# A change to a kernel

A Trainium2 kernel in raw Bass. Each change is traced through the code before it is run; then its result is given, and at the end why.

## The inputs

From the reference program:

~~~python
kernel_name = 'mk_macaron_d1_jaxref_r2_a18db4'
~~~

The reference program's inputs, by name, type and shape:

~~~text
L0_attn_x: float32 [8, 1024, 512]
L0_attn_Wq: float32 [256, 512]
L0_attn_Wk: float32 [256, 512]
L0_attn_Wv: float32 [512, 512]
L0_attn_Wog: float32 [512, 512]
L0_attn_Wi: float32 [8, 512]
L0_attn_bi: float32 [8]
L0_attn_Wf: float32 [8, 512]
L0_attn_bf: float32 [8]
L0_attn_ln_w: float32 [512]
L0_attn_ln_b: float32 [512]
L0_attn_Wout: float32 [512, 512]
L0_ffn_U1: float32 [512, 128]
L0_ffn_V1: float32 [128, 2048]
L0_ffn_b1: float32 [2048]
L0_ffn_U2: float32 [2048, 128]
L0_ffn_V2: float32 [128, 512]
L0_ffn_b2: float32 [512]
~~~

## The kernel

This version passes the check below. Parts that the changes do not touch are left out, as marked.

~~~python
from contextlib import ExitStack
import concourse.bass as bass
from concourse import mybir
P = 128
F32 = mybir.dt.float32
F32R = mybir.dt.float32r
ALU = mybir.AluOpType
ACT = mybir.ActivationFunctionType
LN_EPS = 1e-5
CELL_EPS = 1e-6
CAP = 15.0
class At:
    def __init__(self, pair, offset):
        self.pair, self.offset = pair, offset
    def __add__(self, k):
        return At(self.pair, self.offset + k)
    @property
    def parity(self):
        return self.offset % 2
    def count(self, per_step, more=0):
        return self.pair * (2 * per_step) + (self.offset * per_step + more)
    def turn(self):
        return self.pair + self.offset // 2
def as_f32(ap):
    return ap.bitcast(F32)
def ffn_phase(nc, name, x_in, x_out, weights):
    T, D = x_in.shape
    TOK = 512
    TILES = TOK // P
    KD = D // P
    FT = weights["V1"].shape[1] // P
    NB = T // TOK
# ... lines 33 to 42 stand in the diff
    with ExitStack() as ctx:
        def sb(label, shape, dt=F32):
            return ctx.enter_context(nc.sbuf_tensor(f"{name}_{label}", shape, dt))
        def sem(label):
            return ctx.enter_context(nc.semaphore(f"{name}_{label}"))
        x_ld = sb("x_ld", [P, 2, TILES, D])
        xb = sb("xb", [P, 2, TILES, D])
        xn = sb("xn", [P, TILES, D])
        xt_hi = sb("xt_hi", [P, KD, TOK], F32R)
        xt_lo = sb("xt_lo", [P, KD, TOK], F32R)
# ... lines 53 to 61 left out
        to_bank = [ctx.enter_context(nc.psum_tensor(f"{name}_to{i}", [P, 512], F32)) for i in range(2)]
        p_bank = ctx.enter_context(nc.psum_tensor(f"{name}_pb", [P, TOK], F32))
        q_bank = ctx.enter_context(nc.psum_tensor(f"{name}_qb", [P, TOK], F32))
# ... lines 65 to 67 left out
        xn_done, xb_done = sem("xn_done"), sem("xb_done")
        turned, xt_hi_done, xt_lo_done = sem("turned"), sem("xt_hi_done"), sem("xt_lo_done")
        p_done, p_hi_done, p_lo_done = sem("p_done"), sem("p_hi_done"), sem("p_lo_done")
        h_done, gelu_done, h_hi_done, h_lo_done = sem("h_done"), sem("gelu_done"), sem("h_hi_done"), sem("h_lo_done")
        h_used, q_hi_done, q_lo_done = sem("h_used"), sem("q_hi_done"), sem("q_lo_done")
        o_done, y_done, stored = sem("o_done"), sem("y_done"), sem("stored")
# ... lines 74 to 79 left out
        def steps(eng, front, step):
            front(At(0, 0))
            step(At(0, 0), True, True, True)
            with eng.Fori(0, NB // 2 - 2) as pair:
                for u in (1, 2):
                    step(At(pair, u), False, True, True)
            step(At(0, NB - 3), False, True, True)
            step(At(0, NB - 2), False, True, False)
            step(At(0, NB - 1), False, False, False)
        @block.sync
        def _(sp):
            def load(n):
                sp.dma_start(x_ld[:, n.parity], src_of(n, src)).then_inc(loaded[n.parity], 16)
# ... lines 93 to 112 stand in the diff
            def front(n, first=False):
                pool.wait_ge(stats_done, n.count(TILES, TILES))
                nc.gpsimd.tensor_tensor(veps[:, :], mv[:, :, 1], weights["ln_eps"][:, 0:TILES], ALU.add).then_inc(veps_done, 1)
                pool.wait_ge(veps_done, n.count(1, 1))
                nc.gpsimd.tensor_tensor(rstd[:, :], veps[:, :], minus_half[:, 0:TILES], ALU.pow).then_inc(rstd_done, 1)
                if not first:
                    pool.wait_ge(y_done, (n + -1).count(TILES))
                for j in range(TILES):
                    nc.gpsimd.tensor_tensor(xb[:, n.parity, j], x_ld[:, n.parity, j], b2_half[:, :], ALU.add)\
                        .then_inc(xb_done, 1)
# ... lines 123 to 128 left out
        def _(act):
            def turn(n, k):
                act.wait_ge(turned, n.count(KD, k + 1))
                nc.scalar.activation(xt_hi[:, k], to_bank[k % 2][:, :], ACT.Copy).then_inc(xt_hi_done, 1)
# ... lines 133 to 144 left out
            def step(n, first, ahead, stats_ahead):
# ... lines 146 to 164 left out
        def _(dve):
# ... lines 166 to 177 left out
            def turn(n, k):
                dve.wait_ge(xt_hi_done, n.count(KD, k + 1))
                nc.vector.tensor_tensor(xt_lo[:, k], to_bank[k % 2][:, :], as_f32(xt_hi[:, k]), ALU.subtract)\
                    .then_inc(xt_lo_done, 1)
# ... lines 182 to 184 left out
            def residual(n, j):
                if j == 0:
                    dve.wait_ge(xb_done, n.count(TILES, TILES))
                    dve.wait_ge(stored, n.count(16))
                dve.wait_ge(o_done, n.count(TILES, j + 1))
                nc.vector.tensor_tensor(y_out[:, j], to_bank[j % 2][:, :], xb[:, n.parity, j], ALU.add)\
                    .then_inc(y_done, 1)
            def front(n):
# ... lines 193 to 202 left out
                for i, k in enumerate(MATRICES):
                    dve.wait_ge(w_rounded, i + 1)
                    nc.vector.scalar_tensor_tensor(w[k][1][:, :], weights[k][:, :], 0.5 if k == "V2" else 1.0,
                                                   as_f32(w[k][0][:, :]), ALU.mult, ALU.subtract).then_inc(w_split, 1)
# ... lines 207 to 210 left out
            def step(n, first, ahead, stats_ahead):
                for j in range(FT):
                    moments_of = STATS_AT.index(j - 1) if stats_ahead and j - 1 in STATS_AT else None
                    if moments_of is not None:
                        dve.wait_ge(stats_raw, (n + 2).count(TILES, moments_of + 1))
                    dve.wait_ge(h_hi_done, n.count(FT, j + 1))
                    nc.vector.tensor_tensor(h_lo[:, j % RING], h[:, j % RING], as_f32(h_hi[:, j % RING]), ALU.subtract)\
                        .then_inc(h_lo_done, 1)
                    if moments_of is not None:
                        tile_moments(moments_of)
                    if stats_ahead and j in STATS_AT:
                        tile_stats(n + 2, STATS_AT.index(j))
                    if ahead and 0 <= j - NORM_AT < TILES:
# ... lines 224 to 231 stand in the diff
                dve.wait_ge(q_hi_done, n.count(1, 1))
                nc.vector.tensor_tensor(q_lo[:, :], q_bank[:, :], as_f32(q_hi[:, :]), ALU.subtract).then_inc(q_lo_done, 1)
                if not ahead:
                    for j in range(TILES):
                        residual(n, j)
            steps(dve, front, step)
        @block.tensor
        def _(pe):
# ... lines 240 to 243 left out
            def turn(n, k, first=False):
                if k == 0:
                    pe.wait_ge(xn_done, n.count(TILES, TILES))
                    if not first:
                        pe.wait_ge(y_done, (n + -1).count(TILES))
                if k >= 2:
                    pe.wait_ge(xt_lo_done, n.count(KD, k - 1))
                for j in range(TILES):
                    last = nc.tensor.transpose(to_bank[k % 2][:, j * P:(j + 1) * P], xn[:, j, k * P:(k + 1) * P], ident[:, :])
                last.then_inc(turned, 1)
            def p_product(n):
                pe.wait_ge(p_lo_done, n.count(1))
                for k in range(KD):
                    pe.wait_ge(xt_lo_done, n.count(KD, k + 1))
                    last = product(p_bank[:, :], u1_hi[:, k * P:(k + 1) * P], u1_lo[:, k * P:(k + 1) * P],
# ... lines 259 to 268 left out
            def q_product(n, j):
# ... lines 270 to 273 left out
                last = product(q_bank[:, :], u2_hi[:, r], u2_lo[:, r], h_hi[:, j % RING], h_lo[:, j % RING],
                               j == 0, j == FT - 1)
                last.then_inc(h_used, 1)
            def o_product(n, j, behind_turn):
                if j == 0:
                    pe.wait_ge(q_lo_done, n.count(1, 1))
                if j < 2 and behind_turn:
                    pe.wait_ge(xt_lo_done, (n + 1).count(KD, KD - 1 + j))
                else:
                    pe.wait_ge(y_done, n.count(TILES, j - 1))
                t = slice(j * P, (j + 1) * P)
                product(to_bank[j % 2][:, :], q_hi[:, t], q_lo[:, t], v2_hi[:, :], v2_lo[:, :], True, True)\
                    .then_inc(o_done, 1)
            def front(n):
                for k in range(KD):
                    turn(n, k, first=True)
                pe.wait_ge(w_split, 1)
                p_product(n)
                pe.wait_ge(w_split, len(MATRICES))
            def step(n, first, ahead, stats_ahead):
                for j in range(FT + LAG):
                    if j < FT:
# ... lines 296 to 303 stand in the diff
                        turn(n + 1, TURN_AT.index(j))
                if not ahead:
                    for j in range(TILES):
                        o_product(n, j, False)
            steps(pe, front, step)
def mlstm_phase(nc, x_in, x_out, seq, weights):
    T, D = x_in.shape
    H = 8
    DK, DV = 32, D // H
    DV1 = DV + 1
    C = P
    TOK = 2 * C
    KD = D // P
    G = 2
    HG = H // G
    NS = T // TOK
    GATES = 40
    ROWS = 72
# ... lines 322 to 325 left out
    with ExitStack() as ctx:
# ... lines 327 to 342 left out
        xt_hi, xt_lo = sb("xt_hi", [P, KD, TOK], F32R), sb("xt_lo", [P, KD, TOK], F32R)
# ... lines 344 to 349 left out
        v1 = sb("v1", [P, 2, 2, H, DV1])
        og = sb("og", [P, D])
# ... lines 352 to 362 left out
        state_bd = sb("state_bd", [P, G, HG, DV1])
        den, rden = sb("den", [P, G, HG]), sb("rden", [P, G, HG])
        h, ho = sb("h", [P, D]), sb("ho", [P, D])
        h_stats, h_mv, h_veps, h_rstd = sb("h_stats", [P, 6]), sb("h_mv", [P, 2]), sb("h_veps", [P, 1]), sb("h_rstd", [P, 1])
        hot_hi, hot_lo = sb("hot_hi", [P, KD, C], F32R), sb("hot_lo", [P, KD, C], F32R)
        keep_m, keep_c = sb("keep_m", [H, 1]), sb("keep_c", [P, 1])
        wb = [psum(f"wb{i}", [P, 512]) for i in range(2)]
        gb = psum("gb", [P, 512])
# ... lines 371 to 380 stand in the diff
        ln_loaded = [sem("ln_loaded0"), sem("ln_loaded1")]
        CHAIN = 14
        MADE = 9
        sel_head, sel_part, mask, head_mask = (weights[k] for k in ("sel_head", "sel_part", "mask", "head_mask"))
# ... lines 385 to 398 left out
        def _(sp):
# ... lines 400 to 405 left out
            def step(n, res, ln):
                if ln:
                    sp.wait_ge(S["turned"], (n + 1).count(2, 2))
                    load_ln(n + 3)
                sp.wait_ge(S["y_done"], n.count(2, 2))
                sp.dma_start(part(n, dst), y_out[:, :, :]).then_inc(S["stored"], 16)
                if res:
                    load_res(n + 1)
# ... lines 414 to 425 left out
        def _(pool):
# ... lines 427 to 444 left out
            def spread(n, c):
                if c == 1 and n.parity == 1:
                    pool.wait_ge(S["keep_c_done"], n.turn() + 1)
                for g in range(G):
                    pool.wait_ge(S["c_done"], n.count(4, 2 * c + g + 1))
                    nc.gpsimd.tensor_tensor(state_bd[:, g], state[:, g].unsqueeze(1).broadcast_to([P, HG, DV1]),
                                            head_mask[:, :].unsqueeze(2).broadcast_to([P, HG, DV1]), ALU.mult)\
                        .then_inc(S["bd_done"], 1)
            def h_rstd_of(n, c):
                pool.wait_ge(S["h_stats_done"], n.count(2, c + 1))
                nc.gpsimd.tensor_tensor(h_veps[:, :], h_mv[:, 1:2], weights["cell_eps"][:, 0:1], ALU.add).then_inc(S["h_veps_done"], 1)
                pool.wait_ge(S["h_veps_done"], n.count(2, c + 1))
                nc.gpsimd.tensor_tensor(h_rstd[:, :], h_veps[:, :], minus_half[:, 0:1], ALU.pow).then_inc(S["h_rstd_done"], 1)
            def front(n):
                x_rstd(At(0, 0))
                x_rstd(At(0, 1))
# ... lines 461 to 463 left out
            def step(n, ahead, ln_ahead):
                if ln_ahead:
                    x_rstd(n + 2)
                spread(n, 0)
# ... lines 468 to 475 stand in the diff
        @block.scalar
        def _(act):
            for k in ("gate", "qk", "vo", "out"):
                act.wait_ge(weights["cell_loaded"][k], 16)
                nc.scalar.activation(w[k][0][:, :], staged[:, offsets[k]:offsets[k] + sizes[k]], ACT.Copy)\
                    .then_inc(S["w_rounded"], 1)
# ... lines 482 to 488 stand in the diff
                for i, r in enumerate((0, 32)):
                    nc.scalar.activation(gate[:, i], gb[r:r + H, 0:TOK], ACT.Tanh, bias=weights["gate_bias"][r:r + H, :],
                                         scale=1.0 / CAP).then_inc(S["tanh_done"], 1)
            def q_evac(n):
                act.wait_ge(S["q_mm"], n.count(1, 1))
                nc.scalar.activation(q_s[:, :], wb[0][:, :], ACT.Copy, scale=QK_SCALE).then_inc(S["q_done"], 1)
            def q_spread(n):
                act.wait_ge(S["q_done"], n.count(1, 1))
                act.wait_ge(S["s_done"], n.count(4))
                for j in range(HG):
                    nc.scalar.activation(q_bd[:, :, :, j], q_s[:, :, :].rearrange("p g (c t) -> p g c t", c=2), ACT.Copy,
                                         scale=head_mask[:, j:j + 1]).then_inc(S["q_bd_done"], 1)
            def k_evac(n):
                act.wait_ge(S["k_mm"], n.count(1, 1))
                nc.scalar.activation(k_t[:, n.parity], wb[1][:, :], ACT.Copy).then_inc(S["k_done"], 1)
            def v_evac(n, c):
                act.wait_ge(S["v_mm"], n.count(2, c + 1))
                nc.scalar.activation(v1[:, n.parity, c, :, 0:DV], wb[c][:, :].rearrange("p (h e) -> p h e", e=DV), ACT.Copy)\
                    .then_inc(S["v_done"], 1)
# ... lines 508 to 514 stand in the diff
                act.wait_ge(S["cols_done"], n.count(1, 1))
                nc.scalar.activation(e_last[:, :, :], cols[:, n.parity, :, 64:72], ACT.Exp).then_inc(S["e_cols_done"], 1)
                nc.scalar.activation(e_m[:, n.parity], cols[:, n.parity, :, 32:40], ACT.Exp, scale=-1.0).then_inc(S["e_cols_done"], 1)
            def e_d_evac(n):
                act.wait_ge(S["exp_d_mm"], n.count(1, 1))
                nc.scalar.activation(e_d[:, n.parity], wb[0][:, :], ACT.Exp).then_inc(S["e_d_done"], 1)
            def decay_weights(n, g):
                act.wait_ge(S["e_done"], n.count(4, 2 * g + 2))
                nc.scalar.activation(wt[:, g], wt[:, g], ACT.Exp).then_inc(S["wt_done"], 1)
            def hot_evac(n, c):
                act.wait_ge(S["hot_mm"], n.count(2, c + 1))
                nc.scalar.activation(hot_hi[:, :, :], wb[c][:, :], ACT.Copy).then_inc(S["hot_hi_done"], 1)
            def front(n):
                act.wait_ge(S["made"], MADE)
                turn(n)
                gate_tanh(n)
                q_evac(n)
                k_evac(n)
                v_evac(n, 0)
                e_cols(n)
                og_evac(n, 0)
                e_d_evac(n)
# ... lines 537 to 562 stand in the diff
            def x_stats(n):
                dve.wait_ge(ln_loaded[n.parity], (n.turn() + 1) * 16)
                for j in range(2):
                    nc.vector.bn_stats(stats[:, j], x_ln[:, n.parity, j]).then_inc(S["stats_raw"], 1)
                dve.wait_ge(S["stats_raw"], n.count(2, 2))
            def x_moments(n):
                for j in range(2):
                    nc.vector.bn_aggr(mv[:, j], stats[:, j]).then_inc(S["stats_done"], 1)
            def x_norm(n):
                dve.wait_ge(S["rstd_done"], n.count(1, 1))
                for j in range(2):
                    nc.vector.tensor_scalar(x_ln[:, n.parity, j], x_ln[:, n.parity, j], mv[:, j, 0:1], rstd[:, j:j + 1],
                                            ALU.subtract, ALU.mult).then_inc(S["xn_done"], 1)
            def turn(n):
# ... lines 577 to 583 stand in the diff
                def link(ins):
                    links[0] += 1
                    ins.then_inc(S["chain"], 1)
                    dve.wait_ge(S["chain"], n.count(CHAIN, links[0]))
                f, i, m, m_prev = gate[:, 0], gate[:, 1], m_run[:, 1:TOK + 1], m_run[:, 0:TOK]
                dve.wait_ge(S["tanh_done"], n.count(2, 2))
                link(nc.vector.tensor_scalar(gate[:, :, :], gate[:, :, :], CAP, None, ALU.mult))
                if n.parity == 0:
                    link(nc.vector.tensor_scalar(m_run[:, 0:1], m_run[:, TOK:TOK + 1], keep_m[:, 0:1], None, ALU.mult))
                    nc.vector.tensor_scalar(keep_m[:, :], keep_m[:, :], -1.0, 1.0, ALU.mult, ALU.add).then_inc(S["keep_m_done"], 1)
                    dve.wait_ge(S["keep_m_done"], n.turn() + 1)
# ... lines 595 to 605 left out
                for c in range(2):
                    t = slice(c * C, (c + 1) * C)
                    last = (c + 1) * C - 1
# ... lines 609 to 624 left out
            def q_decayed(n):
                dve.wait_ge(S["e_d_done"], n.count(1, 1))
                dve.wait_ge(S["q_done"], n.count(1, 1))
                nc.vector.tensor_tensor(q_d[:, n.parity], q_s[:, :], e_d[:, n.parity], ALU.mult).then_inc(S["q_d_done"], 1)
            def exponents(n, g):
                dve.wait_ge(S["d_bc_done"], n.count(2, g + 1))
                dve.wait_ge(S["cols_done"], n.count(1, 1))
                for c in range(2):
                    for j in range(HG):
                        r = g * HG + j
                        last = nc.vector.scalar_tensor_tensor(wt[:, g, c, j * C:(j + 1) * C], d_bc[:, j, c * C:(c + 1) * C],
                                                              cols[:, n.parity, c, r:r + 1], mask[:, :], ALU.add, ALU.min)
                    last.then_inc(S["e_done"], 1)
            def attend(n, c, g):
                dve.wait_ge(S["wt_done"], n.count(2, g + 1))
                dve.wait_ge(S["s_done"], n.count(4, 2 * c + g + 1))
                nc.vector.tensor_tensor(a[:, g], s_b[:, :], wt[:, g, c], ALU.mult).then_inc(S["a_done"], 1)
            def normalise(n, c):
                dve.wait_ge(S["n_done"], n.count(2, c + 1))
# ... lines 644 to 646 left out
                nc.vector.scalar_tensor_tensor(den[:, :, :], qn, -1.0, e_m[:, n.parity, c].rearrange("p (g h) -> p g h", g=G),
                                               ALU.mult, ALU.max).then_inc(S["den_step"], 1)
                dve.wait_ge(S["den_step"], n.count(8, 4 * c + 1))
                nc.vector.tensor_tensor(den[:, :, :], qn, den[:, :, :], ALU.max).then_inc(S["den_step"], 1)
                dve.wait_ge(S["den_step"], n.count(8, 4 * c + 2))
                nc.vector.tensor_scalar(den[:, :, :], den[:, :, :], CELL_EPS, None, ALU.add).then_inc(S["den_step"], 1)
                dve.wait_ge(S["den_step"], n.count(8, 4 * c + 3))
                nc.vector.reciprocal(rden[:, :, :], den[:, :, :]).then_inc(S["den_step"], 1)
                dve.wait_ge(S["den_step"], n.count(8, 4 * c + 4))
                nc.vector.tensor_tensor(h[:, :].rearrange("p (g h e) -> p g h e", g=G, e=DV), num[:, :, :, 0:DV],
# ... lines 657 to 667 stand in the diff
                    dve.wait_ge(S["keep_c_turned"], n.turn() + 1)
                    nc.vector.tensor_scalar(state[:, :, :], state[:, :, :], keep_c[:, 0:1], None, ALU.mult).then_inc(S["keep_c_done"], 1)
            def h_statistics(n, c):
                dve.wait_ge(S["h_done"], n.count(2, c + 1))
                nc.vector.bn_stats(h_stats[:, :], h[:, :]).then_inc(S["h_stats_raw"], 1)
                dve.wait_ge(S["h_stats_raw"], n.count(2, c + 1))
            def h_moments():
                nc.vector.bn_aggr(h_mv[:, :], h_stats[:, :]).then_inc(S["h_stats_done"], 1)
            def gated(n, c):
                dve.wait_ge(S["h_rstd_done"], n.count(2, c + 1))
                nc.vector.tensor_scalar(h[:, :], h[:, :], h_mv[:, 0:1], h_rstd[:, 0:1], ALU.subtract, ALU.mult)\
                    .then_inc(S["h_norm_done"], 1)
                dve.wait_ge(S["h_norm_done"], n.count(2, c + 1))
                dve.wait_ge(S["ogw_done"], n.count(4, 2 * c + 2))
                nc.vector.tensor_tensor(h[:, :], h[:, :], ogw[:, n.parity, c], ALU.mult).then_inc(S["h_scaled_done"], 1)
                dve.wait_ge(S["h_scaled_done"], n.count(2, c + 1))
                nc.vector.tensor_tensor(ho[:, :], h[:, :], ogb[:, n.parity, c], ALU.add).then_inc(S["ho_done"], 1)
# ... lines 685 to 688 left out
            def residual(n, c):
                if c == 0:
                    dve.wait_ge(S["res_loaded"], n.count(16, 16))
                    dve.wait_ge(S["stored"], n.count(16))
                dve.wait_ge(S["y_mm"], n.count(2, c + 1))
                nc.vector.tensor_tensor(y_out[:, c], wb[c][:, :], x_res[:, c], ALU.add).then_inc(S["y_done"], 1)
            def front(n):
# ... lines 696 to 700 left out
                for i, k in enumerate(("gate", "qk", "vo", "out")):
                    dve.wait_ge(S["w_rounded"], i + 1)
                    nc.vector.tensor_tensor(w[k][1][:, :], staged[:, offsets[k]:offsets[k] + sizes[k]], as_f32(w[k][0][:, :]),
                                            ALU.subtract).then_inc(S["w_split"], 1)
                    if k == "gate":
                        turn(n)
                        dve.wait_ge(S["made"], MADE)
                        gate_chain(n)
                        x_norm(At(0, 1))
# ... lines 710 to 750 stand in the diff
        @block.tensor
        def _(pe):
            def product(out, pairs):
                for i, (w_hi, w_lo, m_hi, m_lo) in enumerate(pairs):
                    nc.tensor.matmul(out, w_hi, m_hi, start=(i == 0), stop=False)
# ... lines 756 to 772 stand in the diff
                pe.wait_ge(S["xt_lo_done"], n.count(2, 2))
                pe.wait_ge(S["cols_done"], n.count(1))
                cols_of = [slice(k * GATES, (k + 1) * GATES) for k in range(KD)]
                product(gb[0:GATES, 0:TOK], [(w["gate"][0][:, s], w["gate"][1][:, s], xt_hi[:, k], xt_lo[:, k])
                                             for k, s in enumerate(cols_of)]).then_inc(S["gates_done"], 1)
            def qk_part(bank, n, base):
                for g in range(G):
                    at = [slice(k * 2 * G * P + base + g * P, k * 2 * G * P + base + (g + 1) * P) for k in range(KD)]
                    last = product(bank[:, g * TOK:(g + 1) * TOK],
                                   [(w["qk"][0][:, s], w["qk"][1][:, s], xt_hi[:, k], xt_lo[:, k]) for k, s in enumerate(at)])
                return last
            def q_proj(n):
                qk_part(wb[0], n, 0).then_inc(S["q_mm"], 1)
            def k_proj(n):
                qk_part(wb[1], n, G * P).then_inc(S["k_mm"], 1)
            def vo_part(bank, c, base):
                t = slice(c * C, (c + 1) * C)
                at = [slice(k * 2 * D + base, k * 2 * D + base + D) for k in range(KD)]
                return product(bank[:, :], [(xt_hi[:, k, t], xt_lo[:, k, t], w["vo"][0][:, s], w["vo"][1][:, s])
                                            for k, s in enumerate(at)])
# ... lines 793 to 799 stand in the diff
                    last = nc.tensor.transpose(gb[:, 256 + c * ROWS:256 + (c + 1) * ROWS], rows[0:ROWS, c * C:(c + 1) * C],
                                               ident[0:ROWS, 0:ROWS])
                last.then_inc(S["rows_turned"], 1)
            def turn_k(n):
                pe.wait_ge(S["k_done"], n.count(1, 1))
                pe.wait_ge(S["v_done"], n.count(2, 1))
                for c in range(2):
                    for g in range(G):
                        last = nc.tensor.transpose(wb[0][:, c * 256 + g * P:c * 256 + (g + 1) * P],
                                                   k_t[:, n.parity, g, c * C:(c + 1) * C], ident[:, :])
                last.then_inc(S["kt_mm"], 1)
            def spread_d(n):
                pe.wait_ge(S["k_w_done"], n.count(2, 2))
                for g in range(G):
                    last = nc.tensor.matmul(wb[0][:, g * TOK:(g + 1) * TOK], sel_part[:, g * P:(g + 1) * P],
                                            d_split[:, n.parity], start=True, stop=True)
                last.then_inc(S["exp_d_mm"], 1)
            def broadcast_d(n, g):
                pe.wait_ge(S["e_done"], n.count(4, 2 * g))
                for j in range(HG):
                    r = g * HG + j
                    last = nc.tensor.matmul(d_bc[:, j], sel_head[:, r * P:(r + 1) * P], d_split[:, n.parity], start=True, stop=True)
                last.then_inc(S["d_bc_done"], 1)
            def scores(n, c, g):
                pe.wait_ge(S["a_done"], n.count(4, 2 * c + g))
                pe.wait_ge(S["q_bd_done"], n.count(HG, HG))
                last = nc.tensor.matmul(s_b[:, :], k_t[:, n.parity, g, c * C:(c + 1) * C],
                                        q_bd[:, g, c].rearrange("p h t -> p (h t)"), start=True, stop=True)
                last.then_inc(S["s_done"], 1)
            def numerator(n, c):
                pe.wait_ge(S["h_done"], n.count(2, c))
                pe.wait_ge(S["q_d_done"], n.count(1, 1))
                for g in range(G):
                    pe.wait_ge(S["bd_done"], n.count(4, 2 * c))
                    nc.tensor.matmul(n_b[:, g, 0:HG * DV1], q_d[:, n.parity, g, c * C:(c + 1) * C],
# ... lines 835 to 851 stand in the diff
                    last = nc.tensor.transpose(wb[c][:, k * P:(k + 1) * P], ho[:, k * P:(k + 1) * P], ident[:, :])
                last.then_inc(S["hot_mm"], 1)
            def out_proj(n, c):
                pe.wait_ge(S["hot_lo_done"], n.count(2, c + 1))
# ... lines 856 to 862 stand in the diff
                q_proj(n)
                k_proj(n)
                pe.wait_ge(S["q_done"], n.count(1, 1))
                v_proj(n, 0)
                turn_rows(n)
                turn_k(n)
                og_proj(n, 0)
# ... lines 870 to 930 stand in the diff
                   ident, mask, sel_head, sel_part, head_mask, out):
    Bs, seq, D = x.shape
    x0 = x.rearrange("b s d -> (b s) d")
    y = out.rearrange("b s d -> (b s) d")
    x1 = nc.dram_tensor("x_after_ffn1", [Bs * seq, D], F32, kind="Internal").ap()
    x2 = nc.dram_tensor("x_after_cell", [Bs * seq, D], F32, kind="Internal").ap()
# ... lines 937 to 1001 left out
def kernel(**inputs):
# ... lines 1003 to 1007 left out
    D = x.shape[2]
# ... lines 1009 to 1049 left out
~~~

## The check

Each version is built for the chip and then run in the instruction-level simulator with its race detector on. The run must end, and the outputs must be finite and agree with the reference within bounds. A version can fail by a data race, a semaphore race, a deadlock, NaN or inf, wrong values, a read of memory that it has not written, or a refusal by the build. The simulator fills memory that was never written with NaN and refuses most reads of bytes that still belong to an earlier tile.

## Change 1, to the kernel above

~~~diff
--- before.py
+++ after.py
@@ -33,10 +33,10 @@
     RING = 4
     LAG = 3
     NORM_AT = 5
-    TURN_AT = (11, 12, 14, 15)
-    STATS_AT = (9, 10, 11, 14)
+    TURN_AT = (10, 12, 13, 15)
+    STATS_AT = (9, 10, 11, 13)
     P_BEFORE = 14
-    O_AT = 1
+    O_AT = (1, 2, 4, 6)
     assert NB % 2 == 0 and NB >= 6 and FT == 16 and KD == 4
     src = x_in.rearrange("(n p j) d -> n p j d", p=P, j=TILES)
     dst = x_out.rearrange("(n p j) d -> n p j d", p=P, j=TILES)
@@ -93,20 +93,23 @@
             def src_of(n, view):
                 i = n.pair * 2 + n.offset
                 return view[bass.ds(i, 1)].rearrange("a p j d -> (a p) j d")
-            def step(n, ahead):
-                if ahead:
-                    sp.wait_ge(xn_done, n.count(TILES, TILES))
-                    sp.wait_ge(xb_done, n.count(TILES, TILES))
-                    load(n + 2)
+            def load_behind(n):
+                sp.wait_ge(xn_done, n.count(TILES, TILES))
+                sp.wait_ge(xb_done, n.count(TILES, TILES))
+                load(n + 2)
+            def store(n):
                 sp.wait_ge(y_done, n.count(TILES, TILES))
                 sp.dma_start(src_of(n, dst), y_out[:, :, :]).then_inc(stored, 16)
             load(At(0, 0))
             load(At(0, 1))
-            with sp.Fori(0, NB // 2 - 1) as pair:
+            load_behind(At(0, 0))
+            load_behind(At(0, 1))
+            with sp.Fori(0, NB // 2 - 2) as pair:
                 for u in range(2):
-                    step(At(pair, u), True)
-            step(At(0, NB - 2), False)
-            step(At(0, NB - 1), False)
+                    store(At(pair, u))
+                    load_behind(At(pair, u + 2))
+            for n in range(NB - 4, NB):
+                store(At(0, n))
             sp.wait_ge(stored, 16 * NB)
         @block.gpsimd
         def _(pool):
@@ -224,8 +227,8 @@
                         tile_norm(n + 1, j - NORM_AT)
                     if ahead and j - 1 in TURN_AT:
                         turn(n + 1, TURN_AT.index(j - 1))
-                    if not first and 0 <= j - O_AT < TILES:
-                        residual(n + -1, j - O_AT)
+                    if not first and j in O_AT:
+                        residual(n + -1, O_AT.index(j))
                 if ahead:
                     turn(n + 1, KD - 1)
                     p_evac(n + 1)
@@ -296,8 +299,8 @@
                         h_product(n, j)
                     if ahead and j - LAG == P_BEFORE:
                         p_product(n + 1)
-                    if not first and 0 <= j - O_AT < TILES:
-                        o_product(n + -1, j - O_AT, True)
+                    if not first and j in O_AT:
+                        o_product(n + -1, O_AT.index(j), True)
                     if j >= LAG:
                         q_product(n, j - LAG)
                     if ahead and j in TURN_AT:
@@ -371,10 +374,14 @@
         d_bc = psum("d_bc", [P, HG, TOK])
         s_b = psum("s_b", [P, 512])
         n_b = psum("n_b", [P, G, 512])
+        og_bank = (wb[1], s_b)
+        new_part = slice(HG * DV1, HG * DV1 + DV1)
+        def xt_bank(b):
+            return d_bc[:, 2 * b:2 * b + 2].rearrange("p h t -> p (h t)")
         names = """w_rounded w_split made stats_raw stats_done veps_done rstd_done xn_done turned xt_hi_done xt_lo_done
             gates_done tanh_done chain keep_m_done rows_turned cols_done e_cols_done exp_d_mm e_d_done
             q_mm q_done k_mm k_done v_mm v_done og_mm og_tanh_done og_done ogw_done kt_mm k_w_done q_d_done
-            d_bc_done e_done wt_done s_done a_done n_done den_step h_done c_mm c_done keep_c_done keep_c_turned bd_done
+            d_bc_done e_done wt_done s_done a_done n_done den_step h_done c_done keep_c_done keep_c_turned bd_done
             h_stats_raw h_stats_done h_veps_done h_rstd_done h_norm_done h_scaled_done ho_done
             hot_mm hot_hi_done hot_lo_done y_mm y_done stored res_loaded q_bd_done"""
         S = {k: sem(k) for k in names.split()}
@@ -468,8 +475,8 @@
                 h_rstd_of(n, 0)
                 if ahead:
                     out_gate(n + 1, 0)
+                h_rstd_of(n, 1)
                 spread(n, 1)
-                h_rstd_of(n, 1)
                 if ahead:
                     out_gate(n + 1, 1)
             steps(pool, front, step)
@@ -482,7 +489,7 @@
             def turn(n):
                 for b in range(2):
                     act.wait_ge(S["turned"], n.count(2, b + 1))
-                    nc.scalar.activation(xt_hi[:, 2 * b:2 * b + 2], wb[b][:, :], ACT.Copy).then_inc(S["xt_hi_done"], 1)
+                    nc.scalar.activation(xt_hi[:, 2 * b:2 * b + 2], xt_bank(b), ACT.Copy).then_inc(S["xt_hi_done"], 1)
             def gate_tanh(n):
                 act.wait_ge(S["gates_done"], n.count(1, 1))
                 act.wait_ge(S["chain"], n.count(CHAIN))
@@ -508,7 +515,7 @@
             def og_evac(n, c):
                 act.wait_ge(S["og_mm"], n.count(2, c + 1))
                 act.wait_ge(S["ogw_done"], n.count(4, 2 * c))
-                nc.scalar.activation(og[:, :], wb[1 - c][:, :], ACT.Tanh, scale=0.5).then_inc(S["og_tanh_done"], 1)
+                nc.scalar.activation(og[:, :], og_bank[c][:, :], ACT.Tanh, scale=0.5).then_inc(S["og_tanh_done"], 1)
                 act.wait_ge(S["og_tanh_done"], n.count(2, c + 1))
                 nc.scalar.activation(og[:, :], og[:, :], ACT.Copy, scale=0.5, bias=0.5).then_inc(S["og_done"], 1)
             def e_cols(n):
@@ -537,26 +544,29 @@
                 q_spread(n)
                 v_evac(n, 1)
                 og_evac(n, 1)
+                turn(n + 1)
+                gate_tanh(n + 1)
             def step(n, ahead, ln_ahead):
                 decay_weights(n, 0)
                 if ahead:
-                    turn(n + 1)
-                    gate_tanh(n + 1)
+                    q_evac(n + 1)
                 decay_weights(n, 1)
                 if ahead:
-                    q_evac(n + 1)
                     k_evac(n + 1)
                     v_evac(n + 1, 0)
                     e_cols(n + 1)
                     og_evac(n + 1, 0)
                     e_d_evac(n + 1)
+                    v_evac(n + 1, 1)
+                    q_spread(n + 1)
                 hot_evac(n, 0)
                 if ahead:
-                    q_spread(n + 1)
-                    v_evac(n + 1, 1)
+                    og_evac(n + 1, 1)
+                if ln_ahead:
+                    turn(n + 2)
                 hot_evac(n, 1)
-                if ahead:
-                    og_evac(n + 1, 1)
+                if ln_ahead:
+                    gate_tanh(n + 2)
             steps(act, front, step)
         @block.vector
         def _(dve):
@@ -577,7 +587,7 @@
                 for b in range(2):
                     dve.wait_ge(S["xt_hi_done"], n.count(2, b + 1))
                     ks = slice(2 * b, 2 * b + 2)
-                    nc.vector.tensor_tensor(xt_lo[:, ks], wb[b][:, :], as_f32(xt_hi[:, ks]), ALU.subtract)\
+                    nc.vector.tensor_tensor(xt_lo[:, ks], xt_bank(b), as_f32(xt_hi[:, ks]), ALU.subtract)\
                         .then_inc(S["xt_lo_done"], 1)
             def gate_chain(n):
                 links = [0]
@@ -657,11 +667,10 @@
                                         rden[:, :, :].unsqueeze(3).broadcast_to([P, G, HG, DV]), ALU.mult)\
                     .then_inc(S["h_done"], 1)
             def update_state(n, c):
-                dve.wait_ge(S["c_mm"], n.count(2, c + 1))
                 for g in range(G):
                     last = (c + 1) * C - 1
                     nc.vector.scalar_tensor_tensor(state[:, g], state[:, g], e_d[:, n.parity, g, last:last + 1],
-                                                   wb[1][:, g * DV1:(g + 1) * DV1], ALU.mult, ALU.add).then_inc(S["c_done"], 1)
+                                                   n_b[:, g, new_part], ALU.mult, ALU.add).then_inc(S["c_done"], 1)
                 if c == 1 and n.parity == 1:
                     dve.wait_ge(S["c_done"], n.count(4, 4))
                     nc.vector.tensor_scalar(keep_c[:, :], keep_c[:, :], -1.0, 1.0, ALU.mult, ALU.add).then_inc(S["keep_c_turned"], 1)
@@ -710,41 +719,42 @@
                 cols_evac(n)
                 k_weighted(n)
                 q_decayed(n)
+                turn(n + 1)
             def step(n, ahead, ln_ahead):
                 exponents(n, 0)
-                if ahead:
-                    turn(n + 1)
                 exponents(n, 1)
                 attend(n, 0, 0)
-                if ahead:
-                    gate_chain(n + 1)
+                if ln_ahead:
+                    x_stats(n + 2)
                 attend(n, 0, 1)
                 if ln_ahead:
-                    x_stats(n + 2)
+                    x_moments(n + 2)
+                if ahead:
+                    gate_chain(n + 1)
                 normalise(n, 0)
-                if ln_ahead:
-                    x_moments(n + 2)
                 update_state(n, 0)
+                attend(n, 1, 0)
                 if ahead:
                     cols_evac(n + 1)
                 h_statistics(n, 0)
                 if ahead:
                     k_weighted(n + 1)
                 h_moments()
-                attend(n, 1, 0)
+                attend(n, 1, 1)
+                gated(n, 0)
                 if ln_ahead:
                     x_norm(n + 2)
-                gated(n, 0)
-                attend(n, 1, 1)
                 normalise(n, 1)
+                h_statistics(n, 1)
                 update_state(n, 1)
-                h_statistics(n, 1)
+                h_moments()
                 hot_evac(n, 0)
-                h_moments()
+                if ahead:
+                    q_decayed(n + 1)
                 gated(n, 1)
+                if ln_ahead:
+                    turn(n + 2)
                 residual(n, 0)
-                if ahead:
-                    q_decayed(n + 1)
                 hot_evac(n, 1)
                 residual(n, 1)
             steps(dve, front, step)
@@ -756,17 +766,12 @@
                     nc.tensor.matmul(out, w_lo, m_hi, start=False, stop=False)
                     last = nc.tensor.matmul(out, w_hi, m_lo, start=False, stop=(i == len(pairs) - 1))
                 return last
-            def turn(n, first=False):
+            def turn(n):
                 pe.wait_ge(S["xn_done"], n.count(2, 2))
                 for b in range(2):
-                    if not first:
-                        if b == 0:
-                            pe.wait_ge(S["og_tanh_done"], n.count(2))
-                        else:
-                            pe.wait_ge(S["y_done"], (n + -1).count(2))
                     for k in (2 * b, 2 * b + 1):
                         for j in range(2):
-                            last = nc.tensor.transpose(wb[b][:, (k % 2) * TOK + j * P:(k % 2) * TOK + (j + 1) * P],
+                            last = nc.tensor.transpose(d_bc[:, k, j * P:(j + 1) * P],
                                                        x_ln[:, n.parity, j, k * P:(k + 1) * P], ident[:, :])
                     last.then_inc(S["turned"], 1)
             def gates(n):
@@ -793,7 +798,7 @@
             def v_proj(n, c):
                 vo_part(wb[c], c, 0).then_inc(S["v_mm"], 1)
             def og_proj(n, c):
-                vo_part(wb[1 - c], c, D).then_inc(S["og_mm"], 1)
+                vo_part(og_bank[c], c, D).then_inc(S["og_mm"], 1)
             def turn_rows(n):
                 pe.wait_ge(S["chain"], n.count(CHAIN, CHAIN))
                 for c in range(2):
@@ -835,17 +840,16 @@
                                      state_bd[:, g].rearrange("p h e -> p (h e)"), start=True, stop=False)
                     pe.wait_ge(S["a_done"], n.count(4, 2 * c + g + 1))
                     for j in range(HG):
-                        last = nc.tensor.matmul(n_b[:, g, j * DV1:(j + 1) * DV1], a[:, g, j * C:(j + 1) * C],
-                                                v1[:, n.parity, c, g * HG + j], start=False, stop=(j == HG - 1))
-                last.then_inc(S["n_done"], 1)
+                        nc.tensor.matmul(n_b[:, g, j * DV1:(j + 1) * DV1], a[:, g, j * C:(j + 1) * C],
+                                         v1[:, n.parity, c, g * HG + j], start=False, stop=(j == HG - 1))
             def state_product(n, c):
                 for g in range(G):
                     for j in range(HG):
                         r = g * HG + j
-                        last = nc.tensor.matmul(wb[1][j * DK:(j + 1) * DK, g * DV1:(g + 1) * DV1],
+                        last = nc.tensor.matmul(n_b[j * DK:(j + 1) * DK, g, new_part],
                                                 k_w[:, n.parity, c, r * DK:(r + 1) * DK], v1[:, n.parity, c, r],
                                                 start=True, stop=True)
-                last.then_inc(S["c_mm"], 1)
+                last.then_inc(S["n_done"], 1)
             def turn_h(n, c):
                 pe.wait_ge(S["ho_done"], n.count(2, c + 1))
                 for k in range(KD):
@@ -856,7 +860,7 @@
                 product(wb[c][:, :], [(hot_hi[:, k], hot_lo[:, k], w["out"][0][:, k * D:(k + 1) * D], w["out"][1][:, k * D:(k + 1) * D])
                                       for k in range(KD)]).then_inc(S["y_mm"], 1)
             def front(n):
-                turn(n, first=True)
+                turn(n)
                 pe.wait_ge(S["w_split"], 1)
                 gates(n)
                 pe.wait_ge(S["w_split"], 3)
@@ -870,61 +874,63 @@
                 spread_d(n)
                 pe.wait_ge(S["og_tanh_done"], n.count(2, 1))
                 v_proj(n, 1)
-                pe.wait_ge(S["e_d_done"], n.count(1, 1))
                 og_proj(n, 1)
+                turn(n + 1)
+                gates(n + 1)
                 pe.wait_ge(S["w_split"], 4)
+                pe.wait_ge(S["e_d_done"], 1)
+                pe.wait_ge(S["v_done"], 2)
             def step(n, ahead, ln_ahead):
                 f = n + 1
+                if ahead:
+                    pe.wait_ge(S["xt_lo_done"], f.count(2, 2))
                 broadcast_d(n, 0)
                 if ahead:
-                    turn(f)
-                    gates(f)
+                    if n.offset:
+                        pe.wait_ge(S["y_done"], n.count(2, -1))
+                    q_proj(f)
                 broadcast_d(n, 1)
-                if ahead:
-                    q_proj(f)
+                pe.wait_ge(S["og_tanh_done"], n.count(2, 2))
                 scores(n, 0, 0)
                 if ahead:
+                    pe.wait_ge(S["y_done"], n.count(2))
                     k_proj(f)
                 scores(n, 0, 1)
                 if ahead:
                     pe.wait_ge(S["q_done"], f.count(1, 1))
                     v_proj(f, 0)
                 numerator(n, 0)
-                if ahead:
+                state_product(n, 0)
+                scores(n, 1, 0)
+                if ahead:
+                    turn_rows(f)
+                    turn_k(f)
                     pe.wait_ge(S["k_done"], f.count(1, 1))
+                    og_proj(f, 0)
+                scores(n, 1, 1)
+                if ahead:
+                    spread_d(f)
+                    pe.wait_ge(S["og_tanh_done"], f.count(2, 1))
+                    v_proj(f, 1)
+                numerator(n, 1)
+                state_product(n, 1)
+                if ahead:
+                    pe.wait_ge(S["e_d_done"], f.count(1, 1))
+                else:
+                    pe.wait_ge(S["y_done"], n.count(2, -1))
+                turn_h(n, 0)
+                if ln_ahead:
+                    turn(n + 2)
+                if ahead:
+                    og_proj(f, 1)
+                out_proj(n, 0)
+                if ahead:
+                    pe.wait_ge(S["v_done"], f.count(2, 2))
                 else:
                     pe.wait_ge(S["y_done"], n.count(2))
-                state_product(n, 0)
-                if ahead:
-                    turn_rows(f)
-                    turn_k(f)
-                    pe.wait_ge(S["c_done"], n.count(4, 2))
-                    og_proj(f, 0)
-                scores(n, 1, 0)
-                if ahead:
-                    spread_d(f)
-                scores(n, 1, 1)
-                numerator(n, 1)
-                if ahead:
-                    pe.wait_ge(S["og_tanh_done"], f.count(2, 1))
-                else:
-                    pe.wait_ge(S["c_done"], n.count(4, 2))
-                state_product(n, 1)
-                if ahead:
-                    pe.wait_ge(S["e_d_done"], f.count(1, 1))
-                else:
-                    pe.wait_ge(S["og_tanh_done"], n.count(2, 2))
-                turn_h(n, 0)
-                pe.wait_ge(S["c_done"], n.count(4, 4))
-                if ahead:
-                    v_proj(f, 1)
-                out_proj(n, 0)
-                if ahead:
-                    pe.wait_ge(S["v_done"], f.count(2, 2))
                 turn_h(n, 1)
-                if ahead:
-                    pe.wait_ge(S["y_done"], n.count(2, 1))
-                    og_proj(f, 1)
+                if ln_ahead:
+                    gates(n + 2)
                 out_proj(n, 1)
             steps(pe, front, step)
 def macaron_kernel(nc, x, wqk, wvo, wgate, wout, gate_bias, ln_w, ln_b, u1, v1, b1, u2, v2, b2,
~~~

### Trace

1. The hunks, in order.
- FFN constants: `TURN_AT` (10,12,13,15), `STATS_AT` (9,10,11,13), `O_AT` (1,2,4,6). These touch `to_bank`, `mv`, `turned`, `y_done`.
- FFN sync: the loads into `x_ld` now run further ahead of the stores. Touches `loaded`, `stored`.
- FFN DVE and PE: `residual` and `o_product` fire at `O_AT`.
- mLSTM names: `og_bank = (wb[1], s_b)`, `new_part` = columns 260:325 of `n_b`, `xt_bank` = halves of `d_bc`, and `c_mm` is dropped.
- Pool: `h_rstd_of(n,1)` comes before `spread(n,1)`.
- ACT and DVE: `turn` reads `d_bc`, `og_evac` reads `og_bank`, `update_state` reads `n_b` without a wait, steps are reordered.
- PE: `turn` writes `d_bc` without its `og_tanh_done` and `y_done` waits, `state_product` writes `n_b` and posts `n_done`, the step is reordered.

2. FFN `to_bank`. Tile j uses bank j%2. `o_product` j=2 and j=3 wait `y_done` n.count(4, j-1), which covers the earlier tile on the same bank. `turn(n+1,0)` at j=10 waits `(n + -1).count(TILES)` of its argument, which is 4n, so all residuals of block n-1 (last at j=6) are done. DVE turns fall at j=11, 13, 14 and after the loop. PE turn k=2 at j=13 needs `xt_lo_done` k=0, posted at DVE j=11. k=3 at j=15 needs k=1, posted at DVE j=13. Neither closes a cycle. `xn_done` for n+1 comes at DVE j=5..8, before 10. Stats at j=9,10,11,13 get their moments at 10,11,12,14, after the norms that read `mv`.

3. FFN sync. Loads are 0, 1, 2, 3, then u+4 up to pair NB/2-3, u=1, which is block NB-1. Stores are 0..NB-5 in the loop, then four more, NB in all. In steady state SP runs store(n), then waits for `xb_done` of n+2, loads n+4, then runs store(n+1). Pool's `xb` of n+2 needs `y_done` 4(n+1), already met by store(n). Its stats come in DVE step n. `xn_done` of n+2 comes at step n+1, j=8. residual(n+1,0) at step n+2 needs `stored` 16(n+1), which is store(n), already issued. At the start `load_behind(1)` needs DVE step 0 only, which has no store dependency. Store n+1 waits on `y_done`, which waits on `stored` of n, so one store is in flight at a time.

4. `update_state` without `c_mm`. DVE runs `normalise(n,c)` just before, with `dve.wait_ge(S["n_done"], n.count(2, c + 1))`. `n_done` now rides the last matmul of `state_product`. The Trainium skill (PSUM — Partial Sum Buffer) states that matmuls complete in program order, so both products are covered. The `start=True` in `state_product` clears bits of the bank after the numerator group is finished. It leaves data alone, and DVE reads data. Columns 260..324 fit the 512 of one bank.

5. The reverse hazard: does PE's write to bank `n_b[:, g]` wait for `update_state`'s read of it? Before the change that read was of `wb[1]`, guarded by `c_done` waits on PE, and those are all removed. What is left in `numerator` is `pe.wait_ge(S["bd_done"], n.count(4, 2 * c))`, the same for both g, plus `h_done`, `q_d_done` and `a_done`.
- numerator(n,1): `bd_done` ≥ 4n+2 means both spreads of chunk 0 are done, each after `c_done` 4n+g+1. So update_state(n,0) is complete for both groups. Closed.
- numerator(n+1,0): `bd_done` ≥ 4(n+1) means spread(n,1) is done for both g, so `c_done` 4n+4 is met.
The count is read from the printed kernel: 2*c with four increments a step. For n=0, c=0 it is 0, and the first `state_bd` comes from lines left out. `h_done` n.count(2,c) covers the previous `normalise` reads. The bank is safe.

6. `d_bc` as a turn target. PE `turn(n+2)` writes `d_bc` after numerator(n,1), which waited on `a_done`. That increment follows `wt_done` (ACT), which follows `e_done` 2g+2, so both `exponents(n,g)` reads are complete. Next, broadcast_d(n+1,0) overwrites it. Step n+1 opens with `xt_lo_done` f.count(2,2), f=n+2, when `ahead`. `xt_lo` follows `xt_hi_done`, so the ACT reads are covered too. In the last step `ahead` is false and no turn precedes it, provided `ln_ahead` was false in the step before. `steps` is left out, but the loads imply n+2 < NS. In `front`, turn(1) overwrites turn(0) after gates(0) waited `xt_lo_done` 2. Each `xt_bank(b)` is 2×256 fp32, one bank, so PE writing b=1 beside ACT reading b=0 does not collide.

7. `xt_hi` and `xt_lo` overwrite. In step n PE issues `turn(n + 2)`, then `og_proj(f, 1)`. `vo_part` reads `xt_hi[:, k, t]` and `xt_lo[:, k, t]` of block f=n+1 as the stationary operand. ACT's `turn(n + 2)` writes `xt_hi[:, 2b:2b+2]` after `act.wait_ge(S["turned"], ...)`. Just before it ACT runs `og_evac(n + 1, 1)`, which waits `og_mm` f.count(2,2), posted by the last matmul of `og_proj(f,1)`. So ACT's write follows that product. DVE's `xt_lo` write waits `xt_hi_done`. Closed in the step. In `front` the PE order is og_proj(0,1), turn(1), and ACT runs og_evac(0,1) first.

8. `s_b` as gate bank. og_proj(f,1) writes `s_b` after numerator(n,1) waited `a_done` 4n+4, the last `attend` read. scores(n,0,0) follows `pe.wait_ge(S["og_tanh_done"], n.count(2, 2))`. Closed.

9. `wb[0]` in step n. q_proj(f) waits `y_done` 2n-1, which is residual(n-1,0). For n=0 `front` waited `e_d_done` 1. `n.offset` is nonzero in later steps if `steps` follows the FFN pattern, and those lines are left out. v_proj(f,0) waits `q_done`, but DVE and `q_spread` read `q_s`, not the bank. turn_k waits `v_done`, spread_d waits `k_w_done`, turn_h(n,0) waits `e_d_done`, out_proj waits `hot_lo_done`.
`wb[1]`: k_proj waits `y_done` 2n, og_proj(f,0) waits `k_done`, v_proj(f,1) waits `og_tanh_done`, turn_h(n,1) waits `v_done`.

10. `gb` and `q_s`. gates(n+2) waits `cols_done` through f. turn_rows(f) follows `chain`, hence `tanh_done`. gate_tanh(n+2) waits on the chain of n+1. q_evac(n+1) overwrites `q_s`, which q_decayed(n) read in step n-1. `q_mm` follows `y_done` of residual(n-1,0), later on DVE. ACT's decay_weights(n,0) also waits `e_done`. A completion link exists: none on `q_d_done` until numerator(n,0), which comes after q_proj. The old order had q_decayed between the residuals with the same kind of chain. The DVE queue is strict FIFO, and later increments fire on later completions, but how the detector credits this is not printed. For n=0 the chain runs through `xt_lo_done` of turn(1).

11. Deadlock. DVE gate_chain(n+1) needs gate_tanh(n+1), from the previous step. ACT og_evac(f,0) needs `ogw_done` of out_gate(f-1,1), from the last step. q_spread(f) needs `s_done` 4f, and scores(n,1,1) precedes v_proj(f,1). og_evac(f,1) needs out_gate(f,0), on Pool after h_rstd_of(n,0). PE turn(n+2) needs x_norm(n+2), which precedes normalise(n,1). DVE turn(n+2) needs ACT turn, which needs og_proj(f,1). That comes before out_proj(n,0) on PE, so residual(n,0) is reached. Pool's h_rstd_of(n,1) needs h_moments, after update_state(n,1), with no dependency on Pool's `spread(n,1)` behind it. SP waits `turned` of n+1, met earlier than before.

12. No certain fault was found. The riskiest new accesses are the `n_b` read in `update_state`, closed by `n_done` and `bd_done`, and the `xt_hi` write, closed by the `og_mm` wait in `og_evac`. The remaining risk is a race through same-engine order on `q_s` or the `mv` buffers. The version is expected to pass.

Verdict before the run: it passes the check (chance of passing: 70 in 100).

### Result

The version passed the check.

## Why change 1 passed

A near version failed with a data race:

~~~text
PsumBankConflict: PSUM bank conflict (core 0): DVE READ(cell_n_b) and the earlier PE WRITE(cell_n_b) both use PSUM bank 6, partitions 0-31, and nothing orders them: the earlier instruction is PE instruction #2401 and engine DVE is only synchronized with PE instructions through #2400.
Prior Instruction I-4668 :  PE Matmult out=[dt.float32@cell_n_b_set+260:[[1024, 32], [1, 65]]] in=[dt.float32@cell_v1_set:[[2080, 128], [1, 65]], dt.float32@cell_k_w_set:[[1024, 128], [1, 32]]] start_tensor_calc=True stop_tensor_calc=True tile_size=(128, 32) tile_position=(0, 0) 
[cut]
~~~

From that version to this one (the hunks that bear on the fault; 4 others are left out):

~~~diff
--- before.py
+++ after.py
@@ -668,5 +668,4 @@
                     .then_inc(S["h_done"], 1)
             def update_state(n, c):
-                dve.wait_ge(S["c_mm"], n.count(2, c + 1))
                 for g in range(G):
                     last = (c + 1) * C - 1
@@ -842,7 +841,6 @@
                     pe.wait_ge(S["a_done"], n.count(4, 2 * c + g + 1))
                     for j in range(HG):
-                        last = nc.tensor.matmul(n_b[:, g, j * DV1:(j + 1) * DV1], a[:, g, j * C:(j + 1) * C],
-                                                v1[:, n.parity, c, g * HG + j], start=False, stop=(j == HG - 1))
-                last.then_inc(S["n_done"], 1)
+                        nc.tensor.matmul(n_b[:, g, j * DV1:(j + 1) * DV1], a[:, g, j * C:(j + 1) * C],
+                                         v1[:, n.parity, c, g * HG + j], start=False, stop=(j == HG - 1))
             def state_product(n, c):
                 for g in range(G):
@@ -852,5 +850,5 @@
                                                 k_w[:, n.parity, c, r * DK:(r + 1) * DK], v1[:, n.parity, c, r],
                                                 start=True, stop=True)
-                last.then_inc(S["c_mm"], 1)
+                last.then_inc(S["n_done"], 1)
             def turn_h(n, c):
                 pe.wait_ge(S["ho_done"], n.count(2, c + 1))
~~~

The weak place is bank `n_b[:, g]`. The change makes it hold two PE results: the numerator in columns 0:260 and `state_product` in `new_part`, columns 260:325 (`HG * DV1` = 4 × 65). The Trainium skill (PSUM — Partial Sum Buffer) gives the rule: a PE write and a DVE read collide in one bank and quadrant even on disjoint columns, so the guard goes by bank.

In the near version `last.then_inc(S["n_done"], 1)` closed `numerator`, and `state_product` posted `c_mm`. DVE passed `dve.wait_ge(S["n_done"], n.count(2, c + 1))` while PE went on writing the same bank. The message shows that write: I-4668, `cell_n_b_set+260`, 32 partitions by 65 columns, from `k_w` and `v1`. This is the first matmul of `state_product`, PE #2401, with DVE synchronized only through #2400. The reader is likely `normalise`, since `update_state` still waited on `c_mm` there.

This version moves the `n_done` increment to the last matmul of `state_product`. The same page states that matmuls complete in program order, so the one wait in `normalise` covers both products, and `update_state` follows it on DVE. The next PE write to the bank is held by `h_done` and by `pe.wait_ge(S["bd_done"], n.count(4, 2 * c))`, which follows `c_done`. The simulator pass settles nothing about the chip (not run).

The trace in hindsight. The forecast was right. Step 4 decided it: `n_done` on the last `state_product` matmul. It argued for `update_state`'s read and did not name the bank collision of `normalise`'s read with the `new_part` write, which the near run likely shows; the same line closes both. Step 4's "just before" holds only for c=0: for c=1 `h_statistics(n, 1)` stands between `normalise` and `update_state`, and the `n_done` wait still comes first on DVE. Steps 3, 5, 6 and 9 rested on left-out lines: the Pool step, the first `state_bd`, `steps`, `ln_ahead`, `n.offset`. Step 10 left `q_s` open and leaned on the old order; the result settles that the detector accepts the `q_s` and `mv` orderings, in the simulator only.

To carry over. When a change moves a second matmul result into spare columns of a PSUM bank that another engine reads, check that the semaphore the first reader waits on is incremented by the last matmul into that bank or a later one, or that the second matmul waits until the first reader is done. Disjoint columns do not keep the two engines apart.
